# A change to a kernel

A Trainium2 kernel in raw Bass. Each change is traced through the code before it is run; then its result is given, and at the end why.

## The inputs

From the reference program:

~~~python
kernel_name = 'mk_gnn_preln_d2_gnn_r8_18cc71'
~~~

The reference program's inputs, by name, type and shape:

~~~text
x: float32 [6250, 64]
src: int32 [206250]
dst: int32 [206250]
edge_attr_128: float32 [206250, 128]
edge_attr_64: float32 [206250, 64]
L0_gnn_W1: float32 [128, 64]
L0_gnn_b1: float32 [64]
L0_gnn_W2: float32 [64, 64]
L0_gnn_b2: float32 [64]
L0_gnn_W3: float32 [64, 64]
L0_gnn_b3: float32 [64]
L1_gnn_W_lin: float32 [128, 128]
L1_gnn_b_lin: float32 [128]
L1_gnn_W_out: float32 [64, 128]
L1_gnn_b_out: float32 [64]
~~~

## The kernel

This version passes the check below. Parts that the changes do not touch are left out, as marked.

~~~python
import concourse.bass as bass
from concourse import mybir
from contextlib import ExitStack
P = 128
NODES, EDGES = 6250, 206250
C = 64
RBF = 128
K = 26
CHUNKS = 62
T = K * CHUNKS
EDGES_PAD = P * T
NB = 49
# ... lines 13 to 16 left out
ROW = 496
# ... lines 18 to 25 left out
END_SECTIONS = [(0, 8), (8, 16), (16, 24), (24, 32), (32, 40), (40, 44), (44, 48), (48, NB)]
QUADS = [(b, min(b + 4, NB)) for b in range(0, NB, 4)]
# ... lines 28 to 33 stand in the diff
BANK = 512
assert EDGES <= EDGES_PAD and NODES < NODES_PAD and RP * RC * ROW == EDGES_PAD
assert 2 <= LAG < GROUPS
assert K2 * CHUNKS2 == T and CHUNKS2 % 2 == 0 and CB * (K2 + 1) == BANK
assert CHUNKS % 2 == 0 and ROW < BANK and TURNS * WB == NB and 2 * WB <= PAIR_G and TURNS + 1 < CHUNKS // 2 - 1
fp32 = mybir.dt.float32
bf16 = mybir.dt.bfloat16
i32 = mybir.dt.int32
ALU = mybir.AluOpType
ACT = mybir.ActivationFunctionType
AX = mybir.AxisListType
def section_of(b, sections=SECTIONS):
    return [b0 <= b < b1 for b0, b1 in sections].index(True)
class Chain:
    def __init__(self, eng, sem):
        self.eng, self.sem, self.n = eng, sem, 0
    def step(self, ins):
        self.n += 1
        ins.then_inc(self.sem, 1)
        return self.n
    def then_wait(self, ins):
        self.eng.wait_ge(self.sem, self.step(ins))
# ... lines 56 to 63 left out
def over_channels(ap, n=C):
    return ap.unsqueeze(1).to_broadcast([ap.shape[0], n, ap.shape[1]])
def over_last(ap, n=C):
    return ap.unsqueeze(2).to_broadcast([ap.shape[0], ap.shape[1], n])
def flat(ap):
    return ap.rearrange("p c t -> p (c t)")
# ... lines 70 to 80 left out
def setup_phase(nc, d, s, m):
    with ExitStack() as ctx:
        sb = lambda name, shape, dt=fp32: ctx.enter_context(nc.sbuf_tensor(name, shape, dt))
# ... lines 84 to 88 left out
        def _(sp):
            x_rows = d.x.rearrange("(p b) c -> p b c", b=NB)
            for n, (b0, b1) in enumerate(SETUP_SECTIONS):
# ... lines 92 to 99 left out
            for n, (b0, b1) in enumerate(SETUP_SECTIONS):
# ... lines 101 to 104 left out
        def _(pool):
            nc.gpsimd.iota(m.node_i[:, :], [[1, NB]], base=0, channel_multiplier=NB).then_inc(s.iota_ready, 1)
# ... lines 107 to 112 stand in the diff
            act.dma_start(m.sources[:, :], d.src_rows).then_inc(s.sources_in, 16)
            act.dma_start(m.w2_raw[:, :], d.W2).then_inc(s.w_in, 16)
            act.dma_start(m.b1_raw[:, :], d.b1.rearrange("(c o) -> c o", o=1)).then_inc(s.w_in, 16)
            act.dma_start(m.b23_f[:, 0:C], d.b2.unsqueeze(0).to_broadcast([3, C])).then_inc(s.w_in, 16)
            act.dma_start(m.b23_f[:, C:2 * C], d.b3.unsqueeze(0).to_broadcast([3, C])).then_inc(s.w_in, 16)
# ... lines 118 to 122 left out
            for n, (b0, b1) in enumerate(SETUP_SECTIONS):
# ... lines 124 to 128 left out
        def _(dve):
# ... lines 130 to 132 left out
            def centre(n):
# ... lines 134 to 136 left out
                ch.then_wait(nc.vector.tensor_reduce(mean, m.x[:, b0:b1, :], AX.X, ALU.add))
                ch.then_wait(nc.vector.tensor_scalar(mean, mean, 1.0 / C, None, ALU.mult))
                nc.vector.tensor_tensor(xc[:, b0:b1, :], m.x[:, b0:b1, :], over_last(mean), ALU.subtract).then_inc(s.xc1_ready, 1)
            def spread(n):
                b0, b1 = SETUP_SECTIONS[n]
                var = stat[:, NB + b0:NB + b1]
                dve.wait_ge(s.sq1_ready, n + 1)
                ch.then_wait(nc.vector.tensor_reduce(var, sq[:, b0:b1, :], AX.X, ALU.add))
                nc.vector.tensor_scalar(var, var, 1.0 / C, EPS, ALU.mult, ALU.add).then_inc(s.var1_ready, 1)
# ... lines 146 to 150 left out
            spread(0)
            centre(2)
            finish(0)
            spread(1)
            finish(1)
            spread(2)
# ... lines 157 to 163 stand in the diff
    dve.wait_ge(s.dst_in, 16)
    ch.then_wait(nc.vector.tensor_copy(m.early.dst_f[:, :], m.early.dst_i[:, :]))
    ch.then_wait(nc.vector.tensor_tensor(m.same[:, :], m.early.dst_f[:, 1:T + 1], m.early.dst_f[:, 0:T], ALU.is_equal))
    ch.step(nc.vector.tensor_copy(m.d0[:, :], m.early.dst_f[:, 1:2]))
    ch.step(nc.vector.tensor_copy(m.d0_i[:, :], m.early.dst_i[:, 1:2]))
    ch.then_wait(nc.vector.tensor_tensor(m.link[:, :], m.early.dst_f[:, 1:2], m.early.dst_f[:, T:T + 1], ALU.is_equal))
    ch.then_wait(nc.vector.tensor_tensor(m.link[:, :], m.link[:, :], m.same[:, 0:1], ALU.mult))
    dve.wait_ge(s.w_in, 80)
    ch.step(nc.vector.tensor_scalar(m.w1h[:, :], m.w1_raw[:, :], 0.5, None, ALU.mult))
    ch.step(nc.vector.tensor_scalar(m.b1h[:, :], m.b1_raw[:, :], 0.5, None, ALU.mult))
    dve.wait_ge(s.w3_in, 16)
    ch.step(nc.vector.tensor_scalar(m.w23[0:C, 0:C], m.w2_raw[:, :], 2.0, None, ALU.mult))
    ch.then_wait(nc.vector.tensor_copy(m.b23_hi[:, :], m.b23_f[:, :]))
    ch.then_wait(nc.vector.tensor_tensor(m.b23_r[:, :], m.b23_f[:, :], m.b23_hi[:, :], ALU.subtract))
    ch.then_wait(nc.vector.tensor_copy(m.b23_mid[:, :], m.b23_r[:, :]))
    ch.then_wait(nc.vector.tensor_tensor(m.b23_r[:, :], m.b23_r[:, :], m.b23_mid[:, :], ALU.subtract))
    ch.then_wait(nc.vector.tensor_copy(m.b23_lo[:, :], m.b23_r[:, :]))
    ch.then_wait(nc.vector.tensor_scalar(m.b23_s[:, :], m.b23_hi[:, :], m.ident[0:3, 0:1], None, ALU.mult))
    for part, r in ((m.b23_mid, 1), (m.b23_lo, 2)):
        ch.then_wait(nc.vector.scalar_tensor_tensor(m.b23_s[:, :], part[:, :], m.ident[0:3, r:r + 1], m.b23_s[:, :],
# ... lines 184 to 187 left out
    nc.vector.tensor_scalar(m.first[:, :], m.early.dst_f[:, 1:T + 1], m.d0[:, 0:1], None, ALU.is_equal).then_inc(s.prepared, 1)
    ends = m.early.ends[:, :]
    ch.then_wait(nc.vector.tensor_tensor(ends, m.early.dst_f[:, T + 1:T + 2], m.d0[:, :], ALU.not_equal))
    ch.then_wait(nc.vector.tensor_tensor(ends, ends, m.same[:, 0:1], ALU.mult))
    ch.then_wait(nc.vector.scalar_tensor_tensor(m.carried[:, :], m.d0[:, :], 1.0, ends, ALU.add, ALU.mult))
    ch.then_wait(nc.vector.tensor_scalar(m.carried[:, :], m.carried[:, :], -1.0, None, ALU.add))
def search_table(nc, dve, s, m):
    ch = Chain(dve, s.table_dve)
# ... lines 196 to 206 left out
def sum_phase(nc, d, s, m):
    with ExitStack() as ctx:
        sb = lambda name, shape, dt=fp32: ctx.enter_context(nc.sbuf_tensor(name, shape, dt))
        pb = lambda name, shape: ctx.enter_context(nc.psum_tensor(name, shape, fp32))
# ... lines 211 to 214 left out
        rows = sb("rows1", [P, K, C])
        g = [sb(f"h_src{q}", [P, K, C]) for q in range(2)]
        idx = [sb(f"idx1_{q}", [P, K], i32) for q in range(2)]
        mask = [sb(f"mask1_{q}", [P, C, K + 1]) for q in range(2)]
        msg = sb("msg", [P, C, K + 1])
        run = sb("run", [P, C, K + 1])
# ... lines 221 to 230 left out
        tail_ps, link_ps = turned[:, 0:P], turned[:, P:2 * P]
        carry_ps = pb("carry_ps", [P, BANK])[:, 0:C]
# ... lines 233 to 240 left out
        def _(sp):
# ... lines 242 to 255 left out
            def store(k):
                sp.wait_ge(s.rows1_ready, k + 1)
                sp.dma_start(s1_rows[:, bass.ds(k * K, K), :], rows[:, :, :]).then_inc(s.rows1_stored, 16)
# ... lines 259 to 300 left out
        def _(pe):
# ... lines 302 to 309 left out
            def messages(i, j, first):
# ... lines 311 to 318 left out
                for t in range(n):
                    col = (j % GROUPS) * GC + t * P
                    nc.tensor.matmul(out[:, t, :], spef[q][:, col:col + P], m.w23[:, :], start=(t == 0), stop=False,
                                     skip_group_check=True)
                nc.tensor.matmul(out[:, 0:n, :].rearrange("p t c -> p (t c)"), m.bias_ones[:, :], m.bias_rows[:, 0:n * 2 * C],
                                 start=False, stop=True, skip_group_check=True).then_inc(s.hw_ready, 1)
            def search(w, b, first):
# ... lines 326 to 329 left out
                for c in range(RC):
                    for part in (m.early.table_hi, m.early.table_lo):
                        last = nc.tensor.matmul(found[b % 2][:, 0:ROW + 1], below[:, c, b * P:(b + 1) * P], part[:, c, :],
                                                start=(c == 0 and part is m.early.table_hi), stop=(c == RC - 1 and part is m.early.table_lo))
                last.then_inc(s.found_ready[b % 2], 1)
            def pair(i, first, searching=False, first_turn=False):
                for j in range(PAIR_G):
                    hidden(i, j, first)
                    if j >= LAG - 1:
                        messages(i, j - LAG + 1, first)
                    elif not first:
                        messages(i - 1, j - LAG + 1 + PAIR_G, False)
                    if searching and j % 2 == 0:
                        search(i - 1, j // 2, first_turn)
# ... lines 344 to 359 left out
        def _(act):
# ... lines 361 to 367 left out
            def spread_mask(k, q, first):
                if not first:
                    act.wait_ge(s.scan1_ready, k - 1)
                nc.scalar.copy(mask[q][:, :, 1:], over_channels(m.same[:, bass.ds(k * K, K)])).then_inc(s.mask1_ready, 1)
            def to_rows(k, first):
                act.wait_ge(s.scan1_ready, k + 1)
                if not first:
                    act.wait_ge(s.rows1_stored, 16 * k)
                nc.scalar.copy(rows[:, :, :], run[:, :, 1:].rearrange("p c t -> p t c")).then_inc(s.rows1_ready, 1)
            def pair(i, first, last):
                for j in range(PAIR_G):
                    softplus(i, j)
                    q = j // GROUPS
                    if j % GROUPS == LAG - 1 and not (first and q == 0):
                        to_rows(i * 2 + q - 1, first)
                    if j == LAG:
                        spread_mask(i * 2 + 1, 1, first)
                    if j == GROUPS + LAG and not last:
                        spread_mask(i * 2 + 2, 0, False)
# ... lines 387 to 403 left out
        def _(dve):
# ... lines 405 to 478 left out
            def pair(i, first, searching=False, first_turn=False, last=False):
                for j in range(PAIR_G):
                    if searching and j == 0:
                        below_nodes(i - 1, first_turn)
                    clamp(i, j)
                    if searching and j % 2 == 0 and 0 < j // 2 <= WB:
                        count_edges(i - 1, j // 2 - 1)
                    if j >= 1:
                        softplus_max(i, j - 1, first)
                    elif not first:
                        softplus_max(i - 1, PAIR_G - 1, False)
                    if j >= LAG:
                        message(i, j - LAG, first, last and j - LAG >= GROUPS)
                    elif not first:
                        message(i - 1, j - LAG + PAIR_G, False)
                if searching:
                    for b in range((PAIR_G + 1) // 2 - 1, WB):
                        count_edges(i - 1, b)
# ... lines 497 to 518 left out
def node_phase(nc, d, s, m):
    with ExitStack() as ctx:
        sb = lambda name, shape, dt=fp32: ctx.enter_context(nc.sbuf_tensor(name, shape, dt))
        pb = lambda name, shape: ctx.enter_context(nc.psum_tensor(name, shape, fp32))
# ... lines 523 to 564 left out
        def _(act):
            def output_half(u):
                c0, c1 = QUADS[u]
                act.wait_ge(s.ho_ready, u + 1)
                for b in range(c0, c1):
                    last = nc.scalar.activation(ho[:, b, :], car[u % 2][:, (b - c0) * C:(b - c0 + 1) * C], ACT.Copy, scale=m.has[:, b:b + 1])
# ... lines 571 to 590 left out
        def _(pe):
            pe.wait_ge(s.wab_in, 64)
            def turn_quad(u):
# ... lines 594 to 597 left out
                for b in range(b0, b1):
                    last = nc.tensor.transpose(turn[u % 2][:, (b - b0) * P:(b - b0 + 1) * P], h2[:, b, :], m.ident[:, :])
                last.then_inc(s.turned2, 1)
            def product(u):
# ... lines 602 to 608 left out
                for b in range(b0, b1):
                    at = (b - b0) * P
                    last = nc.tensor.matmul(ab[u % 2][:, at:at + P], h2t[u % 2][:, at:at + P], wab[:, :], start=True, stop=True)
                last.then_inc(s.ab_ready, 1)
                for b in range(b0, b1):
                    at = b - b0
                    last = nc.tensor.matmul(car[u % 2][:, at * C:(at + 1) * C], h2t[u % 2][0:C, at * P:(at + 1) * P], wo2[:, :],
                                            start=True, stop=True)
                last.then_inc(s.ho_ready, 1)
            def carried(u):
# ... lines 619 to 622 left out
                for b in range(b0, b1):
                    last = nc.tensor.matmul(ring[u % 4][:, (b - b0) * (C + 1):(b - b0 + 1) * (C + 1)], ends[:, b, :], m.carry1[:, :],
# ... lines 625 to 635 left out
        def _(dve):
# ... lines 637 to 640 left out
            def normalise(n):
                b0, b1 = SECTIONS[n]
                part = slice(b0, b1)
# ... lines 644 to 661 left out
            dve.sem_inc(s.ends_ready, 1)
            for u, (b0, b1) in enumerate(QUADS):
                dve.wait_ge(s.car1_ready, u + 1)
                quad = ring[u % 4][:, 0:(b1 - b0) * (C + 1)].rearrange("p (b c) -> p b c", c=C + 1)
                ch.step(nc.vector.tensor_tensor(m.x[:, b0:b1, :], m.x[:, b0:b1, :], quad[:, :, 0:C], ALU.add))
                ch.step(nc.vector.tensor_scalar(m.keep[:, b0:b1], quad[:, :, C], -1.0, 1.0, ALU.mult, ALU.add))
                dve.wait_ge(s.node_dve, ch.n)
                dve.sem_inc(s.car1_used, 1)
            normalise(0)
            for n, (b0, b1) in enumerate(SECTIONS):
# ... lines 672 to 678 left out
            ch.step(nc.vector.tensor_tensor(m.keep2[:, :], m.keep[:, :], m.has[:, :], ALU.mult))
            dve.wait_ge(s.node_dve, ch.n)
def softmax_phase(nc, d, s, m):
    with ExitStack() as ctx:
# ... lines 683 to 707 stand in the diff
        mm, e_car = sb("mm", [P, C]), sb("e_car", [P, C])
        carry = sb("carry2", [P, 3, C])
# ... lines 710 to 725 stand in the diff
            load_b(1)
# ... lines 727 to 786 stand in the diff
            exp_of(w_old[:, :], 1)
            exp_of(w_new[:, :], 2)
            exp_of(m.fix[:, 0, :], 3)
            exp_of(e_car[:, :], 4)
# ... lines 791 to 882 stand in the diff
            ch.then_wait(nc.vector.tensor_tensor_scan(open_t[:, 0, 1:], tl[:, 3, :], tl[:, 0, :], 0.0, ALU.mult, ALU.max))
            ch.then_wait(nc.vector.tensor_tensor(w_old[:, :], open_t[:, 0, 0:P], open_t[:, 0, 1:], ALU.subtract))
            nc.vector.tensor_scalar(w_old[:, :], w_old[:, :], 0.0, None, ALU.min).then_inc(s.exp_asked, 1)
            nc.vector.tensor_tensor(w_new[:, :], tl[:, 0, :], open_t[:, 0, 1:], ALU.subtract).then_inc(s.exp_asked, 1)
            dve.wait_ge(s.exp_answered, 2)
            ch.then_wait(nc.vector.tensor_tensor(w_old[:, :], w_old[:, :], tl[:, 3, :], ALU.mult))
            for r in (1, 2):
                ch.then_wait(nc.vector.tensor_tensor(tl[:, r, :], tl[:, r, :], w_new[:, :], ALU.mult))
                ins = nc.vector.tensor_tensor_scan(open_t[:, r, 1:], w_old[:, :], tl[:, r, :], 0.0, ALU.mult, ALU.add)
                if r == 1:
                    ch.then_wait(ins)
                else:
# ... lines 895 to 900 stand in the diff
            dve.wait_ge(s.exp_answered, 4)
            nc.vector.tensor_tensor(m.fix[:, 1:3, :], carry[:, 1:3, :], e_car[:, :].unsqueeze(1).to_broadcast([P, 2, C]),
                                    ALU.mult).then_inc(s.fix_ready, 1)
        @block.tensor
        def _(pe):
            pe.wait_ge(s.open_row_in, 16)
            nc.tensor.transpose(open_ps[0:C, 0:P], open_row[:, C:2 * C], m.ident[:, :]).then_inc(s.open_turned, 1)
# ... lines 908 to 929 stand in the diff
            nc.tensor.transpose(tail_ps[:, 3, :], m.link[:, 0:1].to_broadcast([P, C]), m.ident[:, :]).then_inc(s.tail2_turned, 1)
            pe.wait_ge(s.open2_ready, 1)
            for r in range(3):
                last = nc.tensor.transpose(carry_ps[:, r, :], open_t[:, r, 0:P], m.ident[0:C, 0:C])
            last.then_inc(s.carry2_turned, 1)
def end_phase(nc, d, s, m):
    with ExitStack() as ctx:
        sb = lambda name, shape, dt=fp32: ctx.enter_context(nc.sbuf_tensor(name, shape, dt))
        pb = lambda name, shape: ctx.enter_context(nc.psum_tensor(name, shape, fp32))
# ... lines 939 to 944 left out
        nft = [sb(f"nft{q}", [C, BANK]) for q in range(2)]
        turn = [pb(f"turn3_{q}", [P, BANK]) for q in range(2)]
        prod = [pb(f"prod{q}", [P, BANK]) for q in range(2)]
        car = [pb(f"car2_{q}", [P, BANK]) for q in range(4)]
# ... lines 949 to 964 left out
        def _(pe):
# ... lines 966 to 968 left out
            def carried(u):
# ... lines 970 to 972 left out
                for b in range(b0, b1):
                    last = nc.tensor.matmul(car[u % 4][:, (b - b0) * C:(b - b0 + 1) * C], ends[:, b, :], m.fix[:, 0, :], start=True, stop=True)
# ... lines 975 to 977 left out
                for b in range(b0, b1):
                    last = nc.tensor.matmul(turn[u % 2][:, (b - b0) * 2 * C:(b - b0 + 1) * 2 * C], ends[:, b, :],
                                            m.fix[:, 1:3, :].rearrange("p r c -> p (r c)"), start=True, stop=True)
                last.then_inc(s.addend_ready, 1)
            def turn_quad(u):
# ... lines 983 to 988 left out
                for b in range(b0, b1):
                    last = nc.tensor.transpose(turn[u % 2][0:C, (b - b0) * P:(b - b0 + 1) * P], nf[:, b, :], m.ident[:, :])
                last.then_inc(s.turned3, 1)
            def product(u):
# ... lines 993 to 996 left out
                for b in range(b0, b1):
                    last = nc.tensor.matmul(prod[u % 2][:, (b - b0) * C:(b - b0 + 1) * C],
# ... lines 999 to 1028 left out
        def _(dve):
# ... lines 1030 to 1042 left out
            def divide(n):
                b0, b1 = END_SECTIONS[n]
                own = agg[:, b0:b1, :]
# ... lines 1046 to 1051 left out
            def results(n):
                for u in quads_of(n, END_SECTIONS):
                    b0, b1 = QUADS[u]
                    dve.wait_ge(s.prod_ready, u + 1)
                    nc.vector.tensor_tensor(res[:, b0:b1, :], prod[u % 2][:, 0:(b1 - b0) * C].rearrange("p (b c) -> p b c", c=C),
                                            m.x[:, b0:b1, :], ALU.add).then_inc(s.res_ready, 1)
# ... lines 1058 to 1066 left out
class Semaphores:
    def __init__(self, sem):
# ... lines 1069 to 1077 left out
        self.b_open_ready = sem("b_open_ready")
        self.open_row_in = sem("open_row_in")
# ... lines 1080 to 1088 stand in the diff
        self.factor_ready = sem("factor_ready")
        self.factor_out = sem("factor_out")
# ... lines 1091 to 1140 left out
        self.vct_ready = sem("vct_ready")
        self.v_in = sem("v_in")
        self.mx_ready = sem("mx_ready")
        self.rows2_ready = sem("rows2_ready")
        self.rows2_stored = sem("rows2_stored")
        self.q_ready = sem("q_ready")
        self.w_ready = sem("w_ready")
        self.mask2_ready = sem("mask2_ready")
        self.b_ready = sem("b_ready")
        self.arg_ready = sem("arg_ready")
        self.step_ready = sem("step_ready")
        self.pw_ready = sem("pw_ready")
        self.wt_ready = sem("wt_ready")
        self.sums_ready = sem("sums_ready")
        self.den_copied = sem("den_copied")
        self.num_copied = sem("num_copied")
        self.mask2_zero = sem("mask2_zero")
# ... lines 1158 to 1164 stand in the diff
        self.bo_in = sem("bo_in")
        self.res_ready = sem("res_ready")
# ... lines 1167 to 1180 left out
        self.iota_ready = sem("iota_ready")
# ... lines 1182 to 1184 left out
        self.step_raw = sem("step_raw")
        self.zeros_ready = sem("zeros_ready")
# ... lines 1187 to 1193 stand in the diff
        self.agg2_in = [sem(f"agg2_in{n}") for n in range(len(END_SECTIONS))]
        self.x_in = [sem(f"x_in{n}") for n in range(len(SETUP_SECTIONS))]
        self.agg_in = [sem(f"agg_in{n}") for n in range(len(SECTIONS))]
class Dram:
    def __init__(self, nc, x, src, dst_ext, dst_rows, rbf_t, ef_t, W1, b1, W2, b2, W3, b3, wlin_t, b_lin, wout_t, b_out, out):
# ... lines 1199 to 1215 left out
        self.h1_tab = nc.dram_tensor("h1_tab", [NODES_PAD, C], fp32).ap()
        self.cnt_tab = nc.dram_tensor("cnt_tab", [NODES_PAD + 1, 1], fp32).ap()
# ... lines 1218 to 1223 stand in the diff
        self.x = sb("x_sb", [P, NB, C])
        self.node_i = sb("node_i", [P, NB], i32)
        self.same = sb("same", [P, T])
        self.ident = sb("ident", [P, P])
        self.ident_i = sb("ident_i", [P, P], i32)
# ... lines 1229 to 1233 left out
        self.last_i = sb("last_i", [P, NB], i32)
        self.start_i = sb("start_i", [P, NB], i32)
        self.d0 = sb("d0", [P, 1])
        self.d0_i = sb("d0_i", [P, 1], i32)
        self.turn_node = sb("turn_node", [P, WB, P])
        self.first = sb("first", [P, T])
        self.carried = sb("carried", [P, 1])
        self.carry1 = sb("carry1", [P, C + 1])
# ... lines 1242 to 1247 stand in the diff
        self.link = sb("link", [P, 1])
        self.tail2 = sb("tail2", [P, 3, C])
# ... lines 1250 to 1263 left out
class Early:
    def __init__(self, sb):
        self.dst_i = sb("dst_i", [P, T + 2], i32)
# ... lines 1267 to 1280 left out
        sb = lambda name, shape, dt=fp32: ctx.enter_context(nc.sbuf_tensor(name, shape, dt))
# ... lines 1282 to 1295 left out
    def padded(a, rows, fill=0):
# ... lines 1297 to 1301 left out
    before = np.concatenate([np.full((1,), -1, dst_pad.dtype), dst_pad[:-1]])
    after = np.concatenate([dst_pad[1:], np.full((1,), -1, dst_pad.dtype)])
# ... lines 1304 to 1322 left out
~~~

## The check

Each version is built for the chip and then run in the instruction-level simulator with its race detector on. The run must end, and the outputs must be finite and agree with the reference within bounds. A version can fail by a data race, a semaphore race, a deadlock, NaN or inf, wrong values, a read of memory that it has not written, or a refusal by the build. The simulator fills memory that was never written with NaN and refuses most reads of bytes that still belong to an earlier tile. The race detector takes semaphore waits and drains, with what follows from them, as order. Queue order serves between TensorE's matmuls and transposes, except in the row-tile case below; on another engine it does not order a compute instruction's write after an earlier compute instruction's read, whatever the distance. It also counts as data races, when nothing orders them, two engines on one PSUM bank and 32-partition quadrant, reads included; two matmuls from different row tiles of one tiling mode into one bank and quadrant; and two Pool instructions in which different Q7 cores both read or both write the same 16 partitions, the cores being counted from each operand's start partition. A wait on an engine's compute instruction covers its earlier compute instructions. Most reads of SBUF or PSUM bytes last written under another tensor's name are refused, padding included.

## Change 1, to the kernel above

~~~diff
--- before.py
+++ after.py
@@ -28,6 +28,7 @@
 SKIP = EDGES_PAD + 1
 K2 = 31
 CHUNKS2 = T // K2
+G2 = 3
 BLOCKS = 4
 CB = C // BLOCKS
 EPS = 1e-5
@@ -107,6 +108,9 @@
             nc.gpsimd.iota(m.ident_i[:, :], [[1, P]], base=0, channel_multiplier=-1).then_inc(s.iota_ready, 1)
             nc.gpsimd.iota(m.early.turn_i[:, :, :], [[1, WB], [NB, P]], base=0, channel_multiplier=0).then_inc(s.iota_ready, 1)
             nc.gpsimd.iota(m.early.table_row_i[:, :], [[1, RC]], base=0, channel_multiplier=RC).then_inc(s.iota_ready, 1)
+            nc.gpsimd.iota(m.chunk_end_i[:, :], [[K2, CHUNKS2 - 1]], base=K2, channel_multiplier=0).then_inc(s.iota_ready, 1)
+            nc.gpsimd.iota(m.column_i[:, :], [[1, K2 + 1]], base=0, channel_multiplier=0).then_inc(s.iota_ready, 1)
+            nc.gpsimd.iota(m.max_base_i[:, :], [[1, 1]], base=0, channel_multiplier=CHUNKS2).then_inc(s.iota_ready, 1)
         @block.scalar
         def _(act):
             act.dma_start(m.w1_raw[:, :], d.W1).then_inc(s.w_in, 16)
@@ -157,7 +161,7 @@
             finish(2)
 def prepare(nc, dve, s, m):
     ch = Chain(dve, s.prepare_dve)
-    dve.wait_ge(s.iota_ready, 4)
+    dve.wait_ge(s.iota_ready, 7)
     ch.step(nc.vector.tensor_copy(m.node[:, :], m.node_i[:, :]))
     ch.step(nc.vector.tensor_scalar(m.ident[:, :], m.ident_i[:, :], 0.0, None, ALU.is_equal))
     ch.step(nc.vector.memset(m.bias_ones[:, :], 1.0))
@@ -683,25 +687,34 @@
         sb = lambda name, shape, dt=fp32: ctx.enter_context(nc.sbuf_tensor(name, shape, dt))
         pb = lambda name, shape: ctx.enter_context(nc.psum_tensor(name, shape, fp32))
         K1 = K2 + 1
-        g = [sb(f"ah_src{q}", [P, K2, 2 * C]) for q in range(2)]
+        g = [sb(f"ah_src{r}", [P, K2, 2 * C]) for r in range(G2)]
         vin = sb("vin", [P, K2, C])
         rows = sb("rows2", [P, K2, 2 * C])
         unit = lambda name: sb(name, [P, C, K1])
-        mask = [unit(f"mask2_{q}") for q in range(2)]
         b_run = [unit(f"b_run{q}") for q in range(2)]
-        mx, pw, qs, den, num = unit("mx"), unit("pw"), unit("qs"), unit("den"), unit("num")
-        fm, fm_max = sb("fm", [P, C, K2]), sb("fm_max", [P, C])
-        zb_ps = pb("zb_ps", [P, C * K1])
-        wt_ps = pb("wt_ps", [P, C * K1])
-        zb = zb_ps[:, :].rearrange("p (c t) -> p c t", t=K1)
-        wt = wt_ps[:, :].rearrange("p (c t) -> p c t", t=K1)
-        blocks = [slice(n * CB, (n + 1) * CB) for n in range(BLOCKS)]
+        mx = [unit(f"mx{q}") for q in range(2)]
+        den = [unit(f"den{q}") for q in range(2)]
+        num = [unit(f"num{q}") for q in range(2)]
+        wt = [sb(f"wt{r}", [P, CB, K1]) for r in range(2)]
+        mask = [sb(f"mask2_{q}", [P, CB, K1]) for q in range(2)]
+        bank = lambda name: pb(name, [P, BANK])[:, :].rearrange("p (c t) -> p c t", t=K1)
+        mask_ps = [bank(f"mask_ps{q}") for q in range(2)]
+        zb = [bank(f"zb_ps{r}") for r in range(2)]
+        pw = [bank(f"pw_ps{r}") for r in range(2)]
+        qs = bank("qs_ps")
+        open_ps = pb("open_ps", [P, BANK])
+        parts = [slice(n * CB, (n + 1) * CB) for n in range(BLOCKS)]
+        first_row = g[(CHUNKS2 - 2) % G2][:, 0:K1 // 2, :].rearrange("p t c -> p (t c)")
+        picked = b_run[1]
+        ends_at = sb("ends_at", [P, CHUNKS2 - 1])
+        first_n, first_chunk, first_col = sb("first_n", [P, 1]), sb("first_chunk", [P, 1]), sb("first_col", [P, 1])
+        first_one = sb("first_one", [P, K1])
+        first_i = sb("first_i", [P, 1], i32)
         open_row = sb("open_row", [P, 2 * C])
         open_h2t = sb("open_h2t", [C + 1, P])
         wb = sb("wb", [C + 1, C])
-        open_ps = wt_ps[:, 0:BANK]
-        tail_ps = zb_ps[0:C, 0:BANK].rearrange("p (r n) -> p r n", n=P)
-        carry_ps = zb_ps[:, BANK:BANK + 3 * C].rearrange("p (r c) -> p r c", c=C)
+        tail_ps = flat(zb[0])[0:C, :].rearrange("p (r n) -> p r n", n=P)
+        carry_ps = flat(zb[1])[:, 0:3 * C].rearrange("p (r c) -> p r c", c=C)
         tl = sb("tl", [C, 4, P])
         open_t = sb("open2_t", [C, 3, P + 1])
         w_old, w_new = sb("w_old", [C, P]), sb("w_new", [C, P])
@@ -710,16 +723,19 @@
         block = ctx.enter_context(nc.Block())
         s2_rows = d.s2.rearrange("(p t) c -> p t c", t=T)
         v_rows = d.v.rearrange("(p t) c -> p t c", t=T)
-        LASTP = CHUNKS2 // 2 - 1
+        max_rows = d.maxima.rearrange("(p k) n -> p k n", k=CHUNKS2)
         @block.sync
         def _(sp):
             def load_b(k):
                 if k:
                     sp.wait_ge(s.vct_ready, k)
                 sp.dma_start(vin[:, :, :], v_rows[:, k * K2:(k + 1) * K2, :]).then_inc(s.v_in, 16)
-            def store(k):
+            def store_sums(k):
                 sp.wait_ge(s.rows2_ready, k + 1)
                 sp.dma_start(s2_rows[:, k * K2:(k + 1) * K2, :], rows[:, :, :]).then_inc(s.rows2_stored, 16)
+            def store_max(k):
+                sp.wait_ge(s.mx_ready, BLOCKS * (k + 1))
+                sp.dma_start(max_rows[:, k, :], flat(mx[k % 2])).then_inc(s.mx_stored[k % 2], 16)
             sp.dma_start(wb[0:C, :], d.wlin_t[C:2 * C, 0:C]).then_inc(s.wb_in, 16)
             sp.dma_start(wb[C:C + 1, :], d.b_lin[0:C].unsqueeze(0)).then_inc(s.wb_in, 16)
             load_b(0)
@@ -727,60 +743,85 @@
             for k in range(CHUNKS2):
                 if k + 2 < CHUNKS2:
                     load_b(k + 2)
-                store(k)
+                if k:
+                    store_sums(k - 1)
+                store_max(k)
+            store_sums(CHUNKS2 - 1)
             sp.wait_ge(s.rows2_stored, 16 * CHUNKS2)
+            for q in range(2):
+                sp.wait_ge(s.mx_stored[q], 16 * CHUNKS2 // 2)
         @block.gpsimd
         def _(pool):
             nc.gpsimd.indirect_dma_start(open_row[:, :], None, d.tab2,
                                          bass.IndirectOffsetOnAxis(m.d0_i[:, 0:1], 0)).then_inc(s.open_row_in, 16)
             pool.wait_ge(s.sources_in, 16)
             for k in range(CHUNKS2):
-                if k >= 2:
-                    pool.wait_ge(s.q_ready, BLOCKS * (k - 1))
+                if k >= G2:
+                    pool.wait_ge(s.q_ready, BLOCKS * (k - G2 + 1))
                 for t in range(K2):
-                    nc.gpsimd.indirect_dma_start(g[k % 2][:, t, :], None, d.tab2,
-                                                 bass.IndirectOffsetOnAxis(m.sources[:, k * K2 + t:k * K2 + t + 1], 0)).then_inc(s.gather2_in[k % 2], 16)
+                    nc.gpsimd.indirect_dma_start(g[k % G2][:, t, :], None, d.tab2,
+                                                 bass.IndirectOffsetOnAxis(m.sources[:, k * K2 + t:k * K2 + t + 1], 0)).then_inc(s.gather2_in[k % G2], 16)
+            pool.wait_ge(s.first_found, 1)
+            pool.wait_ge(s.q_ready, BLOCKS * (CHUNKS2 - 1))
+            for q in range(2):
+                pool.wait_ge(s.mx_stored[q], 16 * CHUNKS2 // 2)
+            nc.gpsimd.indirect_dma_start(first_row, None, d.maxima,
+                                         bass.IndirectOffsetOnAxis(first_i[:, 0:1], 0)).then_inc(s.first_row_in, 16)
         @block.scalar
         def _(act):
-            def spread(k, q, first):
-                if not first:
-                    act.wait_ge(s.mx_ready, k - 1)
-                nc.scalar.copy(mask[q][:, :, 1:], over_channels(m.same[:, bass.ds(k * K2, K2)])).then_inc(s.mask2_ready, 1)
+            def spread_mask(k):
+                if k >= 2:
+                    act.wait_ge(s.w_ready, BLOCKS * (k - 1))
+                same = over_channels(m.same[:, k * K2:(k + 1) * K2], CB)
+                nc.scalar.copy(mask_ps[k % 2][:, :, 1:], same).then_inc(s.mask2_ready, 1)
+                nc.scalar.copy(mask[k % 2][:, :, 1:], same).then_inc(s.mask2_ready, 1)
+            def turn_b(k):
                 act.wait_ge(s.v_in, 16 * (k + 1))
-                if not first:
-                    act.wait_ge(s.z2_ready, k - 1)
+                if k >= 2:
+                    act.wait_ge(s.z2_ready, BLOCKS * (k - 1))
                     act.wait_ge(s.b_carry, k)
-                nc.scalar.copy(b_run[q][:, :, 1:], vin[:, :, :].rearrange("p t c -> p c t")).then_inc(s.vct_ready, 1)
-            def weights(k):
-                act.wait_ge(s.step_raw, k + 1)
-                nc.scalar.activation(wt[:, :, 1:], wt[:, :, 1:], ACT.Relu).then_inc(s.step_ready, 1)
-                act.wait_ge(s.arg_ready, k + 1)
-                nc.scalar.activation(pw[:, :, 1:], pw[:, :, 1:], ACT.Exp).then_inc(s.pw_ready, 1)
-                act.wait_ge(s.step_ready, k + 1)
-                nc.scalar.activation(wt[:, :, 1:], wt[:, :, 1:], ACT.Exp, scale=-1.0).then_inc(s.wt_ready, 1)
-            def to_rows(k, first):
-                act.wait_ge(s.sums_ready, 2 * (k + 1))
-                if not first:
+                nc.scalar.copy(b_run[k % 2][:, :, 1:], vin[:, :, :].rearrange("p t c -> p c t")).then_inc(s.vct_ready, 1)
+            def weights(k, b):
+                n, step, share = k * BLOCKS + b, wt[b % 2], pw[b % 2]
+                act.wait_ge(s.step_raw, n + 1)
+                nc.scalar.activation(step[:, :, 1:], step[:, :, 1:], ACT.Relu).then_inc(s.step_ready, 1)
+                act.wait_ge(s.arg_ready, n + 1)
+                nc.scalar.activation(share[:, :, 1:], share[:, :, 1:], ACT.Exp).then_inc(s.pw_ready, 1)
+                act.wait_ge(s.step_ready, n + 1)
+                nc.scalar.activation(step[:, :, 1:], step[:, :, 1:], ACT.Exp, scale=-1.0).then_inc(s.wt_ready, 1)
+                if k:
+                    act.wait_ge(s.sums_ready, 2 * (n - BLOCKS + 1))
+                nc.scalar.copy(share[:, :, 0:1], den[1 - k % 2][:, parts[b], K2:K1]).then_inc(s.d_carry, 1)
+            def sums_to_rows(k, part, cols, copied):
+                act.wait_ge(s.sums_ready, 2 * BLOCKS * (k + 1))
+                if k:
                     act.wait_ge(s.rows2_stored, 16 * k)
-                nc.scalar.copy(rows[:, :, 0:C], den[:, :, 1:].rearrange("p c t -> p t c")).then_inc(s.den_copied, 1)
-                nc.scalar.copy(rows[:, :, C:2 * C], num[:, :, 1:].rearrange("p c t -> p t c")).then_inc(s.num_copied, 1)
+                nc.scalar.copy(rows[:, :, cols], part[k % 2][:, :, 1:].rearrange("p c t -> p t c")).then_inc(copied, 1)
+            def num_to_rows(k):
+                sums_to_rows(k, num, slice(C, 2 * C), s.num_copied)
                 act.wait_ge(s.den_copied, k + 1)
                 act.wait_ge(s.num_copied, k + 1)
                 act.sem_inc(s.rows2_ready, 1)
-            def pair(i, first, last):
-                for q in range(2):
-                    k = i * 2 + q
-                    weights(k)
-                    if not last:
-                        spread(k + 2, q, False)
-                    to_rows(k, first and q == 0)
-            act.wait_ge(s.mask2_zero, 2)
-            spread(0, 0, True)
-            spread(1, 1, True)
-            pair(0, True, False)
-            with act.Fori(1, LASTP) as i:
-                pair(i, False, False)
-            pair(LASTP, False, True)
+            act.wait_ge(s.mask2_zero, 4)
+            act.wait_ge(s.carries_zero, 1)
+            spread_mask(0)
+            turn_b(0)
+            turn_b(1)
+            for k in range(CHUNKS2):
+                if k + 1 < CHUNKS2:
+                    spread_mask(k + 1)
+                weights(k, 0)
+                if k:
+                    sums_to_rows(k - 1, den, slice(0, C), s.den_copied)
+                weights(k, 1)
+                if k:
+                    num_to_rows(k - 1)
+                weights(k, 2)
+                weights(k, 3)
+                if k + 2 < CHUNKS2:
+                    turn_b(k + 2)
+            sums_to_rows(CHUNKS2 - 1, den, slice(0, C), s.den_copied)
+            num_to_rows(CHUNKS2 - 1)
             def exp_of(ap, n):
                 act.wait_ge(s.exp_asked, n)
                 nc.scalar.activation(ap, ap, ACT.Exp).then_inc(s.exp_answered, 1)
@@ -791,92 +832,84 @@
         @block.vector
         def _(dve):
             ch = Chain(dve, s.soft_dve)
-            nc.vector.memset(mask[0][:, :, 0:1], 0.0).then_inc(s.mask2_zero, 1)
-            nc.vector.memset(mask[1][:, :, 0:1], 0.0).then_inc(s.mask2_zero, 1)
-            ch.step(nc.vector.memset(mx[:, :, K2:K1], 0.0))
-            ch.step(nc.vector.memset(m.seg_m[:, :], 0.0))
-            ch.step(nc.vector.memset(den[:, :, K2:K1], 0.0))
-            ch.step(nc.vector.memset(num[:, :, K2:K1], 0.0))
+            for q in range(2):
+                nc.vector.memset(mask_ps[q][:, :, 0:1], 0.0).then_inc(s.mask2_zero, 1)
+                nc.vector.memset(mask[q][:, :, 0:1], 0.0).then_inc(s.mask2_zero, 1)
+                ch.step(nc.vector.memset(wt[q][:, :, 0:1], 0.0))
+            for part in (mx, den, num):
+                ch.step(nc.vector.memset(part[1][:, :, K2:K1], 0.0))
             ch.step(nc.vector.memset(open_h2t[C:C + 1, :], 1.0))
-            dve.wait_ge(s.bo_in, 16)
-            ch.step(nc.vector.tensor_tensor(m.x[:, :, :], m.x[:, :, :], m.bo[:, :].unsqueeze(1).to_broadcast([P, NB, C]), ALU.add))
+            dve.wait_ge(s.soft_dve, ch.n)
+            dve.sem_inc(s.carries_zero, 1)
             dve.wait_ge(s.open_turned, 1)
             ch.step(nc.vector.tensor_copy(open_h2t[0:C, :], open_ps[0:C, 0:P]))
             dve.wait_ge(s.soft_dve, ch.n)
             dve.sem_inc(s.open_h2t_ready, 1)
+            dve.wait_ge(s.bo_in, 16)
+            ch.step(nc.vector.tensor_tensor(m.x[:, :, :], m.x[:, :, :], m.bo[:, :].unsqueeze(1).to_broadcast([P, NB, C]), ALU.add))
             dve.wait_ge(s.b_open_ready, 1)
             nc.vector.tensor_copy(b_run[0][:, :, 0:1], open_ps[:, P:P + C].unsqueeze(2)).then_inc(s.b_carry, 1)
-            dve.wait_ge(s.b_carry, 1)
-            ch.then_wait(nc.vector.memset(wt[:, :, 0:1], 0.0))
-            def spread_b(k, q, first):
+            ch.then_wait(nc.vector.tensor_reduce(first_n[:, :], m.first[:, :], AX.X, ALU.add))
+            ch.then_wait(nc.vector.tensor_scalar(ends_at[:, :], m.chunk_end_i[:, :], first_n[:, 0:1], None, ALU.is_lt))
+            ch.then_wait(nc.vector.tensor_reduce(first_chunk[:, :], ends_at[:, :], AX.X, ALU.add))
+            ch.step(nc.vector.tensor_tensor(first_i[:, :], first_chunk[:, :], m.max_base_i[:, :], ALU.add))
+            ch.then_wait(nc.vector.scalar_tensor_tensor(first_col[:, :], first_chunk[:, :], -float(K2), first_n[:, :], ALU.mult, ALU.add))
+            ch.step(nc.vector.tensor_scalar(first_one[:, :], m.column_i[:, :], first_col[:, 0:1], None, ALU.is_equal))
+            dve.wait_ge(s.soft_dve, ch.n)
+            dve.sem_inc(s.first_found, 1)
+            def carry_b(k):
                 dve.wait_ge(s.vct_ready, k + 1)
-                dve.wait_ge(s.mask2_ready, k + 1)
-                if not first:
-                    nc.vector.tensor_copy(b_run[q][:, :, 0:1], b_run[1 - q][:, :, K2:K1]).then_inc(s.b_carry, 1)
-                    dve.wait_ge(s.b_carry, k + 1)
-                for part in blocks:
-                    nc.vector.tensor_tensor_scan(flat(b_run[q][:, part, :]), flat(mask[q][:, part, :]), flat(b_run[q][:, part, :]), 0.0,
-                                                 ALU.mult, ALU.add).then_inc(s.b_ready, 1)
-            def attention(k, q):
-                dve.wait_ge(s.z2_ready, k + 1)
-                nc.vector.tensor_copy(zb[:, :, 0:1], mx[:, :, K2:K1]).then_inc(s.m_carry, 1)
-                dve.wait_ge(s.m_carry, k + 1)
-                nc.vector.tensor_tensor_scan(flat(mx[:, :, :]), flat(mask[q][:, :, :]), zb_ps[:, :], 0.0,
-                                             ALU.mult, ALU.max).then_inc(s.mx_ready, 1)
-                dve.wait_ge(s.mx_ready, k + 1)
-                nc.vector.tensor_tensor(wt[:, :, 1:], zb[:, :, 1:], mx[:, :, 0:K2], ALU.subtract).then_inc(s.step_raw, 1)
-                nc.vector.scalar_tensor_tensor(pw[:, :, 1:], zb[:, :, 1:], 0.0, mx[:, :, 1:], ALU.max, ALU.subtract).then_inc(s.arg_ready, 1)
-            def first_max(k):
-                for part in (slice(0, C // 2), slice(C // 2, C)):
-                    nc.vector.tensor_tensor(fm[:, part, :], mx[:, part, 1:], over_channels(m.first[:, bass.ds(k * K2, K2)], C // 2),
-                                            ALU.mult).then_inc(s.first_masked, 1)
-                dve.wait_ge(s.first_masked, 2 * (k + 1))
-                nc.vector.tensor_reduce(fm_max[:, :], fm[:, :, :], AX.X, ALU.max).then_inc(s.first_reduced, 1)
-                dve.wait_ge(s.first_reduced, k + 1)
-                nc.vector.tensor_tensor(m.seg_m[:, :], m.seg_m[:, :], fm_max[:, :], ALU.max).then_inc(s.first_kept, 1)
-                dve.wait_ge(s.first_kept, k + 1)
-            def weighted(k, q):
-                dve.wait_ge(s.pw_ready, k + 1)
-                for part in blocks:
-                    nc.vector.tensor_tensor(qs[:, part, 1:], pw[:, part, 1:],
-                                            g[q][:, :, C + part.start:C + part.stop].rearrange("p t c -> p c t"), ALU.mult).then_inc(s.q_ready, 1)
-                nc.vector.tensor_copy(pw[:, :, 0:1], den[:, :, K2:K1]).then_inc(s.d_carry, 1)
-                nc.vector.tensor_copy(qs[:, :, 0:1], num[:, :, K2:K1]).then_inc(s.n_carry, 1)
-            def scale_step(k):
-                dve.wait_ge(s.wt_ready, k + 1)
-                nc.vector.tensor_tensor(wt[:, :, 1:], wt[:, :, 1:], over_channels(m.same[:, bass.ds(k * K2, K2)]), ALU.mult).then_inc(s.w_ready, 1)
-            def sums(k, first):
-                dve.wait_ge(s.d_carry, k + 1)
-                dve.wait_ge(s.w_ready, k + 1)
-                if not first:
-                    dve.wait_ge(s.rows2_ready, k)
-                nc.vector.tensor_tensor_scan(flat(den[:, :, :]), wt_ps[:, :], flat(pw[:, :, :]), 0.0,
-                                             ALU.mult, ALU.add).then_inc(s.sums_ready, 1)
-                dve.wait_ge(s.q_ready, BLOCKS * (k + 1))
-                dve.wait_ge(s.n_carry, k + 1)
-                nc.vector.tensor_tensor_scan(flat(num[:, :, :]), wt_ps[:, :], flat(qs[:, :, :]), 0.0,
-                                             ALU.mult, ALU.add).then_inc(s.sums_ready, 1)
-                dve.wait_ge(s.sums_ready, 2 * (k + 1))
-            def pair(i, first, last):
-                for q in range(2):
-                    k = i * 2 + q
-                    attention(k, q)
-                    if not (last and q == 1):
-                        spread_b(k + 1, 1 - q, False)
-                        first_max(k)
-                    weighted(k, q)
-                    scale_step(k)
-                    sums(k, first and q == 0)
-            spread_b(0, 0, True)
-            pair(0, True, False)
-            with dve.Fori(1, LASTP) as i:
-                pair(i, False, False)
-            pair(LASTP, False, True)
-            for r, part in enumerate((mx, den, num)):
+                dve.wait_ge(s.b_ready, BLOCKS * k)
+                nc.vector.tensor_copy(b_run[k % 2][:, :, 0:1], b_run[1 - k % 2][:, :, K2:K1]).then_inc(s.b_carry, 1)
+            def fill_b(k, b):
+                dve.wait_ge(s.vct_ready, k + 1)
+                dve.wait_ge(s.mask2_ready, 2 * (k + 1))
+                dve.wait_ge(s.b_carry, k + 1)
+                run = flat(b_run[k % 2][:, parts[b], :])
+                nc.vector.tensor_tensor_scan(run, flat(mask_ps[k % 2]), run, 0.0, ALU.mult, ALU.add).then_inc(s.b_ready, 1)
+            def attention(k, b):
+                n, own, logit = k * BLOCKS + b, mx[k % 2][:, parts[b], :], zb[b % 2]
+                dve.wait_ge(s.z2_ready, n + 1)
+                if k >= 2 and b == 0:
+                    dve.wait_ge(s.mx_stored[k % 2], 16 * (k // 2))
+                nc.vector.tensor_tensor_scan(flat(own), flat(mask[k % 2]), flat(logit), 0.0, ALU.mult, ALU.max).then_inc(s.mx_ready, 1)
+                dve.wait_ge(s.mx_ready, n + 1)
+                nc.vector.tensor_tensor(wt[b % 2][:, :, 1:], logit[:, :, 1:], own[:, :, 0:K2], ALU.subtract).then_inc(s.step_raw, 1)
+                nc.vector.scalar_tensor_tensor(pw[b % 2][:, :, 1:], logit[:, :, 1:], 0.0, own[:, :, 1:], ALU.max, ALU.subtract).then_inc(s.arg_ready, 1)
+            def sums(k, b):
+                n, step, share, c = k * BLOCKS + b, wt[b % 2], pw[b % 2], parts[b]
+                dve.wait_ge(s.wt_ready, n + 1)
+                nc.vector.tensor_tensor(step[:, :, 1:], step[:, :, 1:], mask_ps[k % 2][:, :, 1:], ALU.mult).then_inc(s.w_ready, 1)
+                dve.wait_ge(s.pw_ready, n + 1)
+                nc.vector.tensor_tensor(qs[:, :, 1:], share[:, :, 1:],
+                                        g[k % G2][:, :, C + c.start:C + c.stop].rearrange("p t c -> p c t"), ALU.mult).then_inc(s.q_ready, 1)
+                nc.vector.tensor_copy(qs[:, :, 0:1], num[1 - k % 2][:, c, K2:K1]).then_inc(s.n_carry, 1)
+                dve.wait_ge(s.d_carry, n + 1)
+                dve.wait_ge(s.w_ready, n + 1)
+                if k >= 2:
+                    dve.wait_ge(s.rows2_ready, k - 1)
+                nc.vector.tensor_tensor_scan(flat(den[k % 2][:, c, :]), flat(step), flat(share), 0.0, ALU.mult, ALU.add).then_inc(s.sums_ready, 1)
+                dve.wait_ge(s.q_ready, n + 1)
+                dve.wait_ge(s.n_carry, n + 1)
+                nc.vector.tensor_tensor_scan(flat(num[k % 2][:, c, :]), flat(step), flat(qs), 0.0, ALU.mult, ALU.add).then_inc(s.sums_ready, 1)
+                dve.wait_ge(s.sums_ready, 2 * (n + 1))
+            for b in range(BLOCKS):
+                fill_b(0, b)
+            for k in range(CHUNKS2):
+                if k + 1 < CHUNKS2:
+                    carry_b(k + 1)
+                for b in range(BLOCKS):
+                    attention(k, b)
+                    if k + 1 < CHUNKS2:
+                        fill_b(k + 1, b)
+                    if b:
+                        sums(k, b - 1)
+                sums(k, BLOCKS - 1)
+            last = (CHUNKS2 - 1) % 2
+            for r, part in enumerate((mx[last], den[last], num[last])):
                 ch.step(nc.vector.tensor_copy(m.tail2[:, r, :], part[:, :, K2]))
             dve.wait_ge(s.soft_dve, ch.n)
             dve.sem_inc(s.tail2_ready, 1)
-            first_max(CHUNKS2 - 1)
             dve.wait_ge(s.tail2_turned, 1)
             ch.then_wait(nc.vector.tensor_copy(tl[:, :, :], tail_ps[:, :, :]))
             ch.then_wait(nc.vector.memset(open_t[:, :, :], 0.0))
@@ -895,6 +928,10 @@
                     ins.then_inc(s.open2_ready, 1)
             dve.wait_ge(s.carry2_turned, 1)
             ch.then_wait(nc.vector.tensor_copy(carry[:, :, :], carry_ps[:, :, :]))
+            dve.wait_ge(s.first_row_in, 16)
+            ch.then_wait(nc.vector.tensor_tensor(picked[:, :, :], first_row.rearrange("p (c t) -> p c t", t=K1),
+                                                 first_one[:, :].unsqueeze(1).to_broadcast([P, C, K1]), ALU.mult))
+            ch.then_wait(nc.vector.tensor_reduce(m.seg_m[:, :], picked[:, :, :], AX.X, ALU.max))
             ch.then_wait(nc.vector.tensor_tensor(mm[:, :], m.seg_m[:, :], carry[:, 0, :], ALU.max))
             nc.vector.tensor_tensor(m.fix[:, 0, :], m.seg_m[:, :], mm[:, :], ALU.subtract).then_inc(s.exp_asked, 1)
             nc.vector.tensor_tensor(e_car[:, :], carry[:, 0, :], mm[:, :], ALU.subtract).then_inc(s.exp_asked, 1)
@@ -908,22 +945,21 @@
             pe.wait_ge(s.wb_in, 32)
             pe.wait_ge(s.open_h2t_ready, 1)
             nc.tensor.matmul(open_ps[:, P:P + C], open_h2t[:, :], wb[:, :], start=True, stop=True).then_inc(s.b_open_ready, 1)
-            def logits(k, i, q, first):
-                pe.wait_ge(s.b_ready, BLOCKS * (k + 1))
-                pe.wait_ge(s.gather2_in[q], 16 * K2 * (i + 1))
-                if not first:
-                    pe.wait_ge(s.step_raw, k)
-                    pe.wait_ge(s.arg_ready, k)
-                for part in blocks:
-                    nc.tensor.matmul(zb[:, part, 1:], m.ident[:, :], b_run[q][:, part, 1:], start=True, stop=False)
-                    last = nc.tensor.matmul(zb[:, part, 1:], m.ident[:, :],
-                                            g[q][:, :, part].rearrange("p t c -> p c t"), start=False, stop=True)
-                last.then_inc(s.z2_ready, 1)
-            logits(0, 0, 0, True)
-            logits(1, 0, 1, False)
-            with pe.Fori(1, CHUNKS2 // 2) as i:
-                logits(i * 2, i, 0, False)
-                logits(i * 2 + 1, i, 1, False)
+            pe.wait_ge(s.carries_zero, 1)
+            def logits(k, b):
+                n, out, c = k * BLOCKS + b, zb[b % 2], parts[b]
+                pe.wait_ge(s.b_ready, n + 1)
+                if n >= 2:
+                    pe.wait_ge(s.step_raw, n - 1)
+                    pe.wait_ge(s.arg_ready, n - 1)
+                nc.tensor.matmul(out[:, :, 1:], m.ident[:, :], b_run[k % 2][:, c, 1:], start=True, stop=False, skip_group_check=True)
+                nc.tensor.matmul(out[:, :, 0:1], m.ident[:, :], mx[1 - k % 2][:, c, K2:K1], start=False, stop=False, skip_group_check=True)
+                pe.wait_ge(s.gather2_in[k % G2], 16 * K2 * (k // G2 + 1))
+                nc.tensor.matmul(out[:, :, 1:], m.ident[:, :], g[k % G2][:, :, c].rearrange("p t c -> p c t"),
+                                 start=False, stop=True, skip_group_check=True).then_inc(s.z2_ready, 1)
+            for k in range(CHUNKS2):
+                for b in range(BLOCKS):
+                    logits(k, b)
             pe.wait_ge(s.tail2_ready, 1)
             for r in range(3):
                 nc.tensor.transpose(tail_ps[:, r, :], m.tail2[:, r, :], m.ident[:, :])
@@ -1080,9 +1116,9 @@
         self.open_turned = sem("open_turned")
         self.open_h2t_ready = sem("open_h2t_ready")
         self.wb_in = sem("wb_in")
-        self.first_masked = sem("first_masked")
-        self.first_reduced = sem("first_reduced")
-        self.first_kept = sem("first_kept")
+        self.first_row_in = sem("first_row_in")
+        self.first_found = sem("first_found")
+        self.mx_stored = [sem(f"mx_stored{q}") for q in range(2)]
         self.ends2_ready = sem("ends2_ready")
         self.fix_ready = sem("fix_ready")
         self.tail2_ready = sem("tail2_ready")
@@ -1158,7 +1194,7 @@
         self.soft_dve = sem("soft_dve")
         self.b_carry = sem("b_carry")
         self.z2_ready = sem("z2_ready")
-        self.m_carry = sem("m_carry")
+        self.carries_zero = sem("carries_zero")
         self.d_carry = sem("d_carry")
         self.n_carry = sem("n_carry")
         self.wo_in = sem("wo_in")
@@ -1187,7 +1223,7 @@
         self.rbf_in = [sem(f"rbf_in{q}") for q in range(2)]
         self.ef_in = [sem(f"ef_in{q}") for q in range(2)]
         self.gather1_in = [sem(f"gather1_in{q}") for q in range(2)]
-        self.gather2_in = [sem(f"gather2_in{q}") for q in range(2)]
+        self.gather2_in = [sem(f"gather2_in{q}") for q in range(G2)]
         self.idx1_in = [sem(f"idx1_in{q}") for q in range(2)]
         self.found_ready = [sem(f"found_ready{q}") for q in range(2)]
         self.last_in = [sem(f"last_in{j}") for j in range(GROUPS)]
@@ -1218,6 +1254,7 @@
         self.s1 = nc.dram_tensor("s1", [EDGES_PAD, C], fp32).ap()
         self.v = nc.dram_tensor("v", [EDGES_PAD, C], fp32).ap()
         self.tab2 = nc.dram_tensor("tab2", [NODES_PAD, 2 * C], fp32).ap()
+        self.maxima = nc.dram_tensor("maxima", [P * CHUNKS2, C * (K2 + 1)], fp32).ap()
         self.s2 = nc.dram_tensor("s2", [EDGES_PAD, 2 * C], fp32).ap()
 class Resident:
     def __init__(self, sb):
@@ -1242,6 +1279,9 @@
         self.keep = sb("keep", [P, NB])
         self.keep2 = sb("keep2", [P, NB])
         self.seg_m = sb("seg_m", [P, C])
+        self.chunk_end_i = sb("chunk_end_i", [P, CHUNKS2 - 1], i32)
+        self.column_i = sb("column_i", [P, K2 + 1], i32)
+        self.max_base_i = sb("max_base_i", [P, 1], i32)
         self.sources = sb("sources", [P, T], i32)
         self.bo = sb("bo", [P, C])
         self.fix = sb("fix", [P, 3, C])
~~~

### Trace

1. The diff, hunk by hunk.
- `G2 = 3`.
- Three more Pool iotas; `prepare` waits `iota_ready` 7, not 4.
- Softmax tensors: `g` three deep; `mx`, `den`, `num` doubled; `wt` and `mask` are SBUF blocks; `mask_ps`, `zb`, `pw`, `qs`, `open_ps` are PSUM banks; `first_row` overlays `g`; small `first_*` tensors.
- SP: `store_sums`, and `store_max` into `d.maxima`.
- Pool: gathers rotate by three, then one gather of maxima.
- ACT: `spread_mask`, `turn_b`, `weights` per block, row copies, a carry copy into `pw` column 0.
- DVE: per-block `fill_b`, `attention`, `sums`; `first_n` arithmetic; `picked`.
- PE: per-block `logits` with a carry matmul.
- Semaphores, DRAM `maxima`, resident iota tensors.

2. Shapes and banks. T = 26·62 = 1612, so CHUNKS2 = 52, K1 = 32, CB = 16, and 16·32 = 512 fp32 fills one bank. PSUM: `mask_ps` 2, `zb` 2, `pw` 2, `qs` 1, `open_ps` 1, exactly 8. SBUF large parts: before, `g` 31744 + nine units 73728 + `fm` 7936; after, `g` 47616 + eight units 65536 + blocks 8192. Growth is about 8 KiB, and the resident total has left-out lines, so no full sum can be formed.

3. Iotas. Four old plus three new give 7, which `prepare` waits for. `chunk_end_i` holds 31, 62, ..., 1581 (51 values). With `first_n` = 31, no end is below it: chunk 0, column 31. With 1612: chunk 51, column 1612 − 1581 = 31. `first_i` = 52p + chunk matches the "(p k)" rows of `maxima`. The running maxima are at least 0, so the one-hot product and max keep the picked value. This arithmetic closes.

4. Does the last gather overwrite live data? `first_row` lies in g[50 % 3] = g[2], 16·128 = 2048 elements. The wait `q_ready >= 4*51` covers DVE's reads of chunk 50, and those follow `z2_ready`, hence PE's reads. `mx_stored[q] >= 416` covers 26 stores each. In the main loop, k = 3 waits `q_ready` 4, and k = 51 waits 196, which ends chunk 48. Closed.

5. Are `mx` stores ordered? attention(2,0) waits `mx_stored[0] >= 16`; attention(51,0) waits `mx_stored[1] >= 400`, the 25 stores of chunks 1 to 49. Only one store per semaphore is in flight. Closed.

6. `b_run`. turn_b(2) waits `z2_ready` 4 and `b_carry` 2, so PE and carry_b(1) have read b_run[0]. carry_b(1) waits `vct_ready` 2 and `b_ready` 4. fill_b(1,b) waits `b_carry` 2. The last, turn_b(51), waits `z2_ready` 200 and `b_carry` 51. Closed.

7. `mask_ps` is written by ACT and read by DVE. spread_mask(2) waits `w_ready >= 4`, after all fills and products of chunk 0. Its column 0 is set before `mask2_zero` 4. DVE's fill_b(2) waits `mask2_ready` 6. No overlap in the bank.

8. `zb`. logits(n) waits `step_raw` and `arg_ready` n − 1, so attention n − 2 has finished with that bank. The first matmul has `start=True`, which by the Trainium skill's PSUM page clears the whole bank's bits; the column-0 matmul then overwrites, and the last adds on columns 1 to 31. The `mx` carry is safe since fill_b(k,b), whose `b_ready` PE awaits, follows attention(k−1,b) and its `mx_ready` wait.

9. Operand rule: each DVE instruction has at most one PSUM tensor input (`mask_ps` with `b_run` or `step`; `logit` with `mask` or `own`; `share` with `g` or `step`; `qs` with `step`). The requirement is met.

10. `pw` between blocks. attention(k,b) writes pw[b%2] only after sums for n − 2 ended with `dve.wait_ge(s.sums_ready, 2 * (n + 1))` at that n, itself after `pw_ready` and `d_carry`. Reuse across blocks is ordered.

11. `pw` within one block: can ACT and DVE be in the bank together? ACT in weights(0,0) issues Exp on `share[:, :, 1:]` (`pw_ready` 1), Exp on `step` (`wt_ready` 1), then `nc.scalar.copy(share[:, :, 0:1], den[...])` (`d_carry` 1). DVE in sums(0,0) waits `wt_ready` 1, multiplies `step` by the mask, waits `pw_ready` 1, then issues `nc.vector.tensor_tensor(qs[:, :, 1:], share[:, :, 1:], ...)`. Only after that come the `n_carry` copy and `dve.wait_ge(s.d_carry, n + 1)`. Both semaphores waited before the product are incremented before ACT's copy. ACT's copy waits nothing from this block's product: at k = 0 no wait at all, at k >= 1 only `sums_ready` 2(n−3), the previous chunk's block. At n = 100 that is 194, long met.

12. Do the disjoint columns excuse it? `share` is one 2 KiB bank over 128 partitions. The Trainium skill's PSUM page states that a ScalarE access and a VectorE access to one bank and quadrant collide even at disjoint columns. ACT's write of column 0 and DVE's read of columns 1 to 31 are therefore an unordered conflict, from block 0 and in all 208 blocks.

13. Remaining places. SP order load_b(k+2), store_sums(k−1), store_max(k) has no cycle: turn_b(k+1), which load_b(k+2) needs, comes in ACT's trip k−1. ACT's sums_to_rows(k−1) needs `sums_ready` 8k, complete before attention(k,0). DVE's `rows2_ready` k − 1 is fed in ACT's trip k−1. No deadlock appears.

14. Weighing: build, values and progress hold up on the printed lines. The `pw` bank conflict of steps 11 and 12 has no closing line and does not depend on a rare index. The forecast is a data race between ACT's carry copy and DVE's `qs` product in the first block.

Verdict before the run: it fails with a data race (chance of passing: 5 in 100).

### Result

The version failed with a data race.

~~~text
PsumBankConflict: PSUM bank conflict (core 0): DVE READ(pw_ps0) and the earlier Activation WRITE(pw_ps0) both use PSUM bank 4, partitions 0-31, and nothing orders them: the earlier instruction is Activation instruction #1089 and engine DVE is only synchronized with Activation instructions through #1088.
Prior Instruction I-9167 : ACT TensorCopy out=[dt.float32@pw_ps0_set:[[512, 128], [32, 16]]] in=[dt.float32@den1_set+31:[[2048, 128], [32, 16]]]  update:S[d_carry]++1
Current Instruction I-11719 : DVE TensorTensor wait:S[pw_ready]>=1 out=[dt.float32@qs_ps_set+1:[[512, 128], [32, 16], [1, 31]]] in=[dt.float32@pw_ps0_set+1:[[512, 128], [32, 16], [1, 31]], dt.float32@ah_src0_set+64:[[3968, 128], [1, 16], [128, 31]]] op=AluOpType.mult  update:S[q_ready]++1
~~~

## Trying a fix

Steps 11 and 12 found this fault: ACT's instruction #1089 is the `d_carry` copy into `pw_ps0`, bank 4, and DVE's `qs` product is synchronized only through #1088. The product needs the existing `d_carry` wait in front of it; ACT's copy does not depend on that product.

~~~diff
--- before.py
+++ after.py
@@ -882,8 +882,8 @@
                 nc.vector.tensor_tensor(step[:, :, 1:], step[:, :, 1:], mask_ps[k % 2][:, :, 1:], ALU.mult).then_inc(s.w_ready, 1)
                 dve.wait_ge(s.pw_ready, n + 1)
+                dve.wait_ge(s.d_carry, n + 1)
                 nc.vector.tensor_tensor(qs[:, :, 1:], share[:, :, 1:],
                                         g[k % G2][:, :, C + c.start:C + c.stop].rearrange("p t c -> p c t"), ALU.mult).then_inc(s.q_ready, 1)
                 nc.vector.tensor_copy(qs[:, :, 0:1], num[1 - k % 2][:, c, K2:K1]).then_inc(s.n_carry, 1)
-                dve.wait_ge(s.d_carry, n + 1)
                 dve.wait_ge(s.w_ready, n + 1)
                 if k >= 2:
~~~

Each `pw` bank now passes from DVE's `arg_ready` to ACT and back through `d_carry`, so the product follows the carry copy. That copy needs only the same block's earlier ACT work and the previous chunk's `sums_ready`, so the moved wait forms no cycle. No count or space total changes. The printed `mask_ps` and `zb` handoffs close as well. The remaining risk is a second fault beyond block 0 that the early stop hid, so a pass is likely. Chance of passing: 85 in 100.

The patched version passed the check.

The pass bears out the cause, in the simulator only; the patched version was not run on a chip. The patch cures the fault and gives up the overlap of the carry copy with the `qs` product. In the forecast, "needs only" is too narrow: ACT's queue also holds waits such as `rows2_stored` before some of these copies. A `q_ready` n + 1 wait before ACT's copy is another place to mend, not run.

## Why change 1 failed

The deciding rule is on the Trainium skill's PSUM page: two engines on one bank and 32-partition quadrant collide, whatever the columns. Before the change, `pw` was an SBUF unit and DVE itself copied the carry, so there was no bank to share.

On the chip the run can go wrong if the accesses overlap: that page reports error 1004 and mostly wrong data for colliding reads, while a write that collides only with a read landed intact.

The trace in hindsight. Step 11 decided it, by placing both waited increments before ACT's copy and the `d_carry` wait after the product; step 12 added the bank rule. Recounted: 52·4 = 208 blocks; at n = 100 the ACT wait is 2·(100 − 3) = 194; `first_row` lies in g[50 % 3] = g[2] behind `q_ready` 4·51 = 204; the listed SBUF parts grow from 113408 to 121344 bytes, 7936 more. The message confirms block 0. The pass of the patched version, which leaves the `first_row` overlay, the `maxima` stores, the iotas and the `zb` carry matmul alone, settles those doubts and the space that step 2 left open, for the simulator and build only.

To carry over. When a change makes two engines share a PSUM bank, as when a carry copy moves to another engine and its target into PSUM, check that every access by the other engine to the same bank and 32-partition quadrant, disjoint columns included, is ordered against the copy by a wait or a drain or by what follows from them, and not only the access that consumes the copied column.
